# Recommender forward pass: embedding lookup, field-interaction layer, three-layer MLP tower

A Trainium2 kernel in raw Bass, and a series of changes to it. Each change is traced through the code, then its result is given.

The batch of 2048 rows is handled as `NH` = 8 chunks of 256 rows, with five steps per chunk. Small tables are looked up by one-hot matmuls: the vector engine builds planes in `onehot`, the tensor engine sums three bf16 parts of each table in `o_bank`, and `keep_rows` reduces them into `e`; the other fields come by gathers from the GPSIMD queue. The scalar engine spreads `e` into `e_cols`, the tensor engine transposes it into `win_bank`, the vector engine multiplies it by `x0` into `prod`, and the tensor engine contracts that with `m_w` into `z_bank` and feeds the tower through `t_bank`. There is no automatic scheduling: every engine runs a fixed program, and counting semaphores such as `hot_used`, `e_spread`, `t_emptied` and `table_split` order the engines against each other.

## The inputs

The reference program's inputs, by name, type and shape:

~~~text
dense_ctx: float32 [2048, 16]
ids: int32 [2048, 16]
tbl_0: float32 [12500, 16]
tbl_1: float32 [1250, 16]
tbl_2: float32 [1250, 16]
tbl_3: float32 [125000, 16]
tbl_4: float32 [1000, 16]
tbl_5: float32 [1250, 16]
tbl_6: float32 [12500, 16]
tbl_7: float32 [1000, 16]
tbl_8: float32 [12500, 16]
tbl_9: float32 [125000, 16]
tbl_10: float32 [1000, 16]
tbl_11: float32 [12500, 16]
tbl_12: float32 [1250, 16]
tbl_13: float32 [1000, 16]
tbl_14: float32 [125000, 16]
tbl_15: float32 [1000, 16]
r_x0: float32 [2048, 39, 16]
W_top1: float32 [272, 512]
b_top1: float32 [512]
W_top2: float32 [512, 256]
b_top2: float32 [256]
W_top3: float32 [256, 1]
L0_rec_w: float32 [16, 16, 16]
L0_rec_alpha: float32 [624, 16]
L0_rec_hv: float32 [16, 16, 1]
~~~

## The kernel

This version passes the check below.

~~~python
from contextlib import ExitStack
import concourse.bass as bass
from concourse import mybir
B, F, S, D, K = 2048, 39, 16, 16, 16
P = 128
HB = 256
NH = B // HB
CH = 2 * HB
NCH = B // CH
UNITS = 2 * ((F + 7) // 8)
BT = CH // P
NT = B // P
FT = (F + 7) // 8
HP = D // 2
QH = HP // 2
CW = 8
ZW = 2 * K
H1, H2 = 512, 256
VOCAB = [12500, 1250, 1250, 125000, 1000, 1250, 12500, 1000, 12500, 125000, 1000, 12500, 1250, 1000, 125000, 1000]
TP = 125
HOT = [4, 1, 2, 5, 12, 7, 10, 13, 15]
N_FIRST = 4
N_LAST = 7
KT = {f: VOCAB[f] // TP for f in HOT}
KT_AT = {f: sum(KT[g] for g in HOT[:n]) for n, f in enumerate(HOT)}
KT_ALL = sum(KT.values())
PACKS = [HOT[:N_FIRST], HOT[N_FIRST:]]
TABLE_LOADS = [[(0, 112), (112, TP)], [(0, TP)]]
PACK_K = [sum(KT[f] for f in pack) for pack in PACKS]
SIZES = [(0, 1, 8), (1, 5, 10), (5, 9, 8)]
assert all(KT[f] == size for lo, hi, size in SIZES for f in HOT[lo:hi])
SIZE_OF = {f: n for n, (lo, hi, _) in enumerate(SIZES) for f in HOT[lo:hi]}
SUMS = [[1, 2, 4, 5], [7, 10, 13, 12, 15]]
SUM_RUNS = [[(0, 2, 2, 3)], [(0, 3, 1, 3), (3, 2, 1, 3)]]
LAST_RUNS = [SUM_RUNS[0], [(0, 2, 1, 3), (3, 1, 1, 1)]]
SUM_W = 5 * D
def end_hot(n):
    return N_LAST if n == NH - 1 else len(HOT)
def hot_with(k, lo, hi):
    having = [j for j in range(lo, hi) if KT[HOT[j]] > k]
    assert having == list(range(having[0], having[-1] + 1))
    return having[0], having[-1] + 1
UH = FT
UNIT_OF = [0, 1, 4, 2, 3]
FILL_OF = [0, 0, 1, 2, 2]
FILL_STEPS = [[0, 1], [2], [3, 4]]
FILL_BLOCKS = [[0, 1], [4], [2, 3]]
X_TILES = 3
STEP_TILE = [0, 0, 1, 2, 2]
LAST_STEP = [1, 2, 4]
TILE_LOADS = [1, 2, 1]
TILE_ROWS = [32, 16, 32]
TILE_AT = [0, 64, 32]
X_ROWS = sum(TILE_ROWS)
NX = 5
NPROD = 4
NPLANE = 9
Y_TILES, QT = 4, 32
GATHERED = [[[f for f in fs if f not in HOT[:end_hot(n)]] for fs in ([0, 1, 2, 3, 4, 5, 6], [13, 14, 15], [7, 8, 9, 10, 11, 12])] for n in range(NH)]
FILL_PACK = [max([p for p, pack in enumerate(PACKS[:2]) for f in pack if f < top]) for top in (7, 16, 16)]
def _windows():
    found = []
    for ft in range(FT):
        fs = range(8 * ft, min(8 * ft + 8, F))
        found.append(next((base, inner) for base in range(S * D) for inner in range(4, 9)
                          if all(0 <= 256 * f // F - (base + 13 * (f % 8 // 2) + inner * (f % 2))
                                 and (256 * f + 255) // F - (base + 13 * (f % 8 // 2) + inner * (f % 2)) < CW
                                 for f in fs)))
    return found
WINDOWS = _windows()
def window_start(f):
    base, inner = WINDOWS[f // 8]
    return base + 13 * (f % 8 // 2) + inner * (f % 2)
EC = max(window_start(f) for f in range(8 * FT)) + CW
assert max(window_start(f) for f in range(16)) + CW <= 7 * D and min(window_start(f) for f in range(32, F)) >= 13 * D
AT_IDENT, AT_H_MASK, AT_K_MASK, AT_ROW = 0, P, 3 * P, 3 * P + K
N_CONSTS = AT_ROW + len(SIZES)
STEPS = UH * NH
BEFORE = -1
PLANES = {}
for _lo, _hi in [(0, N_FIRST), (N_FIRST, len(HOT))]:
    for _k in range(max(KT[f] for f in HOT[_lo:_hi])):
        PLANES.setdefault(BEFORE, []).append((0, *hot_with(_k, _lo, _hi), _k))
PLANES[0] = [PLANES[BEFORE].pop()]
KEEPS = {}
for _n in range(1, NH):
    _steps = range(1, 3) if _n == 1 else range(4, 7) if _n == 2 else range(7, 11) if _n == 3 else range(UH * (_n - 1) - 4, UH * (_n - 1) + 1)
    _most = max(KT.values())
    for _k in range(_most):
        PLANES.setdefault(_steps[_k * len(_steps) // _most], []).append((_n, *hot_with(_k, 0, end_hot(_n)), _k))
    KEEPS[_steps[-1] + (1 if _n == 1 else 2)] = _n
ALL_PLANES = [plane for s in sorted(PLANES) for plane in PLANES[s]]
PLANE_AT = {(n, lo, k): at for at, (n, lo, hi, k) in enumerate(ALL_PLANES)}
PLANES_BY = {n: max(at for at, plane in enumerate(ALL_PLANES) if plane[0] == n) + 1 for n in range(NH)}
FIRST_PLANES = sum(n == 0 and lo < N_FIRST for n, lo, hi, k in ALL_PLANES)
def kept_at(n, p):
    return p + 1 if n == 0 else n + 2
PE_IDS = 4
JOBS = {BEFORE: [("ids", n, j) for n in range(2) for j in range(0, len(HOT), 2)]}
for _n in range(2, PE_IDS):
    for _j in range(0, len(HOT), 2):
        JOBS.setdefault(2 * _n - 3 + _j // 5, []).append(("ids", _n, _j))
FIRST_JOBS = N_FIRST // 2
IDS_JOBS = (len(HOT) + 1) // 2
for _n in range(NH):
    for _t, _job in [(0, ("l1", _n, 0)), (1, ("l1", _n, 1)), (2, ("l2", _n, 0)), (4, ("l2", _n, 1)), (5, ("l3", _n, 0))]:
        JOBS.setdefault(min(UH * (_n + 1) + _t, STEPS), []).append(_job)
for _s in range(UH, STEPS + 1):
    JOBS.get(_s, []).sort(key=lambda job: job[1])
ALL_JOBS = [job for s in sorted(JOBS) for job in JOBS[s]]
JOB_AT = {job: n for n, job in enumerate(ALL_JOBS)}
def last_ids(n):
    return max(JOB_AT[job] for job in JOB_AT if job[:2] == ("ids", n))
IDLE_TURNS = {(0, 1): 4, (0, 2): 10, (1, 0): 10}
CONTRACTS = {2: [0, 1], 3: [2], 4: [3], 5: [4]}
for _n in range(1, NH):
    CONTRACTS[UH * _n + 3] = [UH * _n, UH * _n + 1, UH * _n + 2]
    CONTRACTS[UH * _n + 5] = [UH * _n + 3, UH * _n + 4]
GATHERS_AFTER = [-1, 1, 2]
IDS_REL = {UH * (n - 1) - 7: n for n in range(PE_IDS, NH)}
def x0_loads(tile):
    return sum(TILE_LOADS[was % X_TILES] for was in range(tile % NX, tile + 1, NX))
CB = 8
CW1, CX = H1 // CB, B // CB
def program(nc, t):
    fp32, bf16, fp16, i32 = mybir.dt.float32, mybir.dt.bfloat16, mybir.dt.float16, mybir.dt.int32
    ALU, ACT = mybir.AluOpType, mybir.ActivationFunctionType
    AX = mybir.AxisListType
    ctx = ExitStack()
    with ctx:
        def sb(name, shape, dt):
            return ctx.enter_context(nc.sbuf_tensor(name, shape, dt))
        def sem(name):
            return ctx.enter_context(nc.semaphore(name))
        banks = [ctx.enter_context(nc.psum_tensor(f"bank{n}", [P, 512], fp32)) for n in range(8)]
        win_bank, o_bank, z_bank, t_bank = banks[0:3], banks[3:5], banks[5], banks[6:8]
        consts = sb("consts", [P, N_CONSTS], fp32)
        ident = consts[:, AT_IDENT:AT_IDENT + P]
        h8_mask = consts[:, AT_H_MASK:AT_H_MASK + 2]
        h4_mask = sb("h4_mask", [P, 2], fp32)
        k_mask = consts[:, AT_K_MASK:AT_K_MASK + K]
        alpha = sb("alpha", [P, FT, K], fp32)
        row_of = sb("row_of", [P, len(SIZES)], fp32)
        id8 = sb("id8", [len(HOT), len(HOT)], fp32)
        alpha_r = sb("alpha_r", [P, 2, FT, K], fp32)
        alpha_p = sb("alpha_p", [P, FT, 3, 3 * K], bf16)
        w_hv = sb("w_hv", [P, 2, D + 1], fp32)
        v_dk = sb("v_dk", [P, 2, D], fp32)
        v_diag = sb("v_diag", [P, 2, 2 * P], fp32)
        m_w = sb("m_w", [P, UH, 2 * P], fp32)
        table = sb("table", [TP, KT_ALL, D], fp32)
        parts = sb("parts", [TP, KT_ALL, 3, D], bf16)
        ids_all = sb("ids_all", [P, NT, S], i32)
        ids_half = sb("ids_half", [len(HOT), B], fp16)
        pick = sb("pick", [len(HOT), len(HOT)], fp16)
        ids_b = sb("ids_b", [P, 2, len(HOT), HB], fp16)
        onehot = sb("onehot", [TP, NPLANE, len(HOT), HB], bf16)
        e = sb("e", [P, NT, EC], fp32)
        e_cols = sb("e_cols", [P, 2, 2, UH * P], fp32)
        x0 = sb("x0", [P, NX, HP * HB], fp32)
        warm = sb("warm", [P, 2], fp32)
        prod = sb("prod", [P, NPROD, HP * HB], fp32)
        spare = prod[:].rearrange("p a c -> p (a c)")
        n_win = FT * D // 2 * P // 2
        at_win = 2 * HP * HB
        windows_c = spare[:, at_win:at_win + n_win].bitcast(bf16).rearrange("p (g d c) -> p g d c", g=FT, d=D // 2)
        assert at_win + n_win <= NPROD * HP * HB
        first_rest = [prod[0:TP, 1, n * PACK_K[0] * D:(n + 1) * PACK_K[0] * D].rearrange("p (k d) -> p k d", d=D) for n in range(2)]
        zeros = sb("zeros", [P, 512], bf16)
        neg_ident = sb("neg_ident", [TP, TP], bf16)
        tower = sb("tower", [P, 10 * HB], fp32)
        h1 = tower[:, 0:4 * HB].rearrange("p (a c) -> p a c", a=H1 // P)
        h2 = tower[:, 4 * HB:6 * HB].rearrange("p (a c) -> p a c", a=H2 // P)
        z_t = tower[:, 6 * HB:10 * HB].rearrange("p (n a c) -> p n a c", n=2, a=2)
        ids_hot = tower[0:len(HOT), 0:B].bitcast(i32)
        ab_t = tower[:, 0:2 * FT * P].rearrange("p (s m) -> p s m", s=2)
        ctx_x = sb("ctx_x", [32 + D, B], fp32)
        ctx_w = sb("ctx_w", [32 + D, H1], fp32)
        w1_z = sb("w1_z", [P, 2, H1], fp32)
        w2 = sb("w2", [P, H1 // P, H2], fp32)
        b_w3 = sb("b_w3", [P, (H1 + 2 * H2) // P], fp32)
        b1, b2, w3 = b_w3[:, 0:H1 // P], b_w3[:, H1 // P:(H1 + H2) // P], b_w3[:, (H1 + H2) // P:]
        w3_col = sb("w3_col", [P, H2 // P, QT], fp32)
        y_rows = sb("y_rows", [P, 2, HB // Y_TILES], fp32)
        in_ids = sem("in_ids")
        in_ids_0 = sem("in_ids_0")
        in_ids_hot = sem("in_ids_hot")
        in_row = sem("in_row")
        in_id8 = sem("in_id8")
        ids_stored = sem("ids_stored")
        in_ids_b = {n: sem(f"in_ids_b_{n}") for n in range(PE_IDS, NH)}
        ids_rel = sem("ids_rel")
        w3_cleared = sem("w3_cleared")
        w3_set = sem("w3_set")
        pick_made = sem("pick_made")
        in_h4 = sem("in_h4")
        in_consts = sem("in_consts")
        in_w_hv = sem("in_w_hv")
        in_alpha = sem("in_alpha")
        in_win = [sem(f"in_win_{n}") for n in range(2)]
        in_table = [sem(f"in_table_{p}") for p in range(2)]
        in_tower = sem("in_tower")
        in_b_w3 = sem("in_b_w3")
        in_ctx = sem("in_ctx")
        in_x0 = [sem(f"in_x0_{slot}") for slot in range(NX)]
        gathered = [[sem(f"gathered_{n}_{j}") for j in range(3)] for n in range(NH)]
        y_stored = [sem(f"y_stored_{n}") for n in range(2)]
        warm_set = sem("warm_set")
        ids_cast = sem("ids_cast")
        padded = sem("padded")
        v_made = sem("v_made")
        v_spread = sem("v_spread")
        alpha_split = sem("alpha_split")
        alpha_rest = sem("alpha_rest")
        table_split = sem("table_split")
        neg_made = sem("neg_made")
        table_rest = sem("table_rest")
        first_left = sem("first_left")
        zeros_set = sem("zeros_set")
        ab_summed = sem("ab_summed")
        alpha_cleared = sem("alpha_cleared")
        ab_t_kept = sem("ab_t_kept")
        m_summed = sem("m_summed")
        m_kept = sem("m_kept")
        hot_made = sem("hot_made")
        hot_used = sem("hot_used")
        rows_kept = sem("rows_kept")
        e_spread = sem("e_spread")
        win_turned = sem("win_turned")
        prod_made = sem("prod_made")
        z_summed = sem("z_summed")
        z_kept = sem("z_kept")
        t_filled = sem("t_filled")
        t_emptied = sem("t_emptied")
        N_TOWER_LOADS, N_CTX_LOADS = 2, 4
        block = ctx.enter_context(nc.Block())
        ab_bank = [win_bank[1], win_bank[1], win_bank[2], win_bank[2], win_bank[2]]
        M_SUMS = [([4], win_bank[1]), ([0, 1], z_bank), ([2, 3], win_bank[2])]
        ab_at, in_bank = [0, P, 0, P, 2 * P], [2, 2, 5, 5, 5]
        _first_k = KT[HOT[N_FIRST]]
        TABLES_LEFT = [(slice(KT_AT[HOT[N_FIRST]], KT_AT[HOT[N_FIRST]] + _first_k), o_bank[1][0:TP, 0:_first_k * D].rearrange("p (k d) -> p k d", d=D)),
                       (slice(KT_AT[HOT[N_FIRST + 1]], KT_ALL), z_bank[0:TP, 0:(PACK_K[1] - _first_k) * D].rearrange("p (k d) -> p k d", d=D))]
        def fill_at(n, j):
            return 3 * n + j
        ids_rows = t["ids_half"].rearrange("s b -> (s b)")[0:len(HOT) * B].rearrange("(n f b) -> n f b", n=NH, b=HB)
        @block.sync
        def _(sp):
            def load_x0(tile):
                n, j = divmod(tile, X_TILES)
                row = n * X_ROWS + TILE_AT[j]
                if tile >= NX:
                    was_n, was_j = divmod(tile - NX, X_TILES)
                    sp.wait_ge(prod_made, was_n * UH + LAST_STEP[was_j] + 1)
                loads = TILE_LOADS[j]
                for i in range(loads):
                    sp.dma_start(x0[i:P:loads, tile % NX, :], t["x0"][row:row + TILE_ROWS[j], :].unsqueeze(1).to_broadcast(
                        [TILE_ROWS[j], P // (TILE_ROWS[j] * loads), HP * HB])).then_inc(in_x0[tile % NX], 16)
            def load_table(p):
                for f in PACKS[p]:
                    rows = t[f"tbl_{f}"].rearrange("(r k) d -> r (k d)", r=TP)
                    for lo, hi in TABLE_LOADS[p]:
                        sp.dma_start(table[lo:hi, KT_AT[f]:KT_AT[f] + KT[f], :].rearrange("r k d -> r (k d)"), rows[lo:hi, :]
                                     ).then_inc(in_table[p], 16)
            def load_ids(n):
                sp.wait_ge(hot_made, PLANES_BY[n - 2])
                sp.dma_start(ids_b[:, n % 2, :, :].rearrange("p f b -> p (f b)"), ids_rows[n].rearrange("f b -> (f b)").unsqueeze(0)
                             .to_broadcast([P, len(HOT) * HB])).then_inc(in_ids_b[n], 16)
            def load_ctx():
                rows = t["w1_ctx"].rearrange("(r a) c -> r a c", a=CB)
                for at in (0, 32):
                    sp.dma_start(ctx_x[at:at + D, :].rearrange("r (a c) -> r a c", a=CB), rows[:, :, CW1:]).then_inc(in_ctx, 16)
                    sp.dma_start(ctx_w[at:at + D, :].rearrange("r (a c) -> r a c", a=CB), rows[:, :, 0:CW1]).then_inc(in_ctx, 16)
            def store_y(n):
                sp.wait_ge(t_emptied, JOB_AT["l3", n, 0] + 1)
                sp.dma_start(t["out"][n].rearrange("(q b) -> q b", q=Y_TILES), y_rows[0:P:QT, n % 2, :]).then_inc(y_stored[n % 2], 16)
            ids = t["ids"].rearrange("(t p) f -> p t f", p=P)
            sp.dma_start(ids_all[:, 0:2, :], ids[:, 0:2, :]).then_inc(in_ids_0, 16)
            load_table(0)
            sp.dma_start(consts[:], t["consts"]).then_inc(in_consts, 16)
            sp.dma_start(w_hv[:], t["w_hv"].rearrange("(a p) h -> p a h", p=P)).then_inc(in_w_hv, 16)
            load_table(1)
            load_x0(0)
            sp.dma_start(ids_all[:, 2:, :], ids[:, 2:, :]).then_inc(in_ids, 16)
            sp.dma_start(h4_mask[:], t["consts"][0:P:2, AT_H_MASK:AT_H_MASK + 2].unsqueeze(0).to_broadcast([2, P // 2, 2])).then_inc(in_h4, 16)
            sp.wait_ge(gathered[0][0], 16 * 2 * len(GATHERED[0][0]))
            load_x0(1)
            sp.wait_ge(gathered[0][1], 16 * 2 * len(GATHERED[0][1]))
            load_x0(2)
            sp.wait_ge(gathered[0][2], 16 * 2 * len(GATHERED[0][2]))
            sp.dma_start(b_w3[:], t["b_w3"]).then_inc(in_b_w3, 16)
            load_x0(3)
            sp.wait_ge(prod_made, 2)
            load_ctx()
            sp.dma_start(w1_z[:], t["w1_z"].rearrange("(a p) n -> p a n", p=P)).then_inc(in_tower, 16)
            sp.wait_ge(prod_made, 4)
            load_x0(4)
            sp.dma_start(w2[:], t["w2"].rearrange("(a p) n -> p a n", p=P)).then_inc(in_tower, 16)
            sp.wait_ge(ids_cast, 2)
            sp.dma_start(ids_rows.rearrange("n f b -> f n b"), ids_half[:].rearrange("f (n b) -> f n b", b=HB)).then_inc(ids_stored, 16)
            sp.wait_ge(ids_stored, 16)
            for tile in range(NX, X_TILES * NH):
                if tile % X_TILES == 0 and PE_IDS - 1 <= tile // X_TILES < NH - 1:
                    load_ids(tile // X_TILES + 1)
                load_x0(tile)
                if tile >= 4 * X_TILES and tile % X_TILES == 0:
                    store_y(tile // X_TILES - 4)
            for n in range(NH - 4, NH):
                store_y(n)
            for n in range(2):
                sp.wait_ge(y_stored[n], 16 * NH // 2)
        @block.gpsimd
        def _(pool):
            pool.wait_ge(in_ids_0, 16)
            for n in range(NH):
                if n == 1:
                    pool.wait_ge(in_ids, 16)
                for j in range(3):
                    if UH * (n - 1) + GATHERS_AFTER[j] > 0:
                        pool.wait_ge(prod_made, UH * (n - 1) + GATHERS_AFTER[j])
                    for f in GATHERED[n][j]:
                        for tile in range(2 * n, 2 * n + 2):
                            nc.gpsimd.indirect_dma_start(
                                out=e[:, tile, f * D:(f + 1) * D], out_offset=None, in_=t[f"tbl_{f}"][:, :],
                                in_offset=bass.IndirectOffsetOnAxis(ap=ids_all[:, tile, f:f + 1], axis=0)
                            ).then_inc(gathered[n][j], 16)
        @block.vector
        def _(dve):
            def make_plane(n, lo, hi, k):
                if k == 0 and n == 0 and lo == 0:
                    dve.wait_ge(t_emptied, FIRST_JOBS)
                elif k == 0 and n < PE_IDS:
                    dve.wait_ge(t_emptied, last_ids(n) + 1)
                elif k == 0:
                    dve.wait_ge(ids_rel, n - PE_IDS + 1)
                at = PLANE_AT[n, lo, k]
                if at >= NPLANE:
                    dve.wait_ge(hot_used, at - NPLANE + 1)
                nc.vector.tensor_scalar(onehot[:, at % NPLANE, lo:hi, :], ids_b[0:TP, n % 2, lo:hi, :],
                                        float(k), None, ALU.is_equal).then_inc(hot_made, 1)
            def keep_rows(n, packs):
                dve.wait_ge(hot_used, FIRST_PLANES if (n, packs) == (0, [0]) else PLANES_BY[n])
                for p in packs:
                    for first, places, fields, apart in (SUM_RUNS if n < NH - 1 else LAST_RUNS)[p]:
                        src = bass.AP(o_bank[p], first * D, [[512, P], [3 * SUM_W, 2], [fields * D, places], [1, fields * D], [SUM_W, 3]])
                        dst = bass.AP(e, 2 * n * EC + SUMS[p][first] * D, [[NT * EC, P], [EC, 2], [apart * D, places], [1, fields * D]])
                        made = nc.vector.tensor_reduce(dst, src, AX.X, ALU.add)
                made.then_inc(rows_kept, 1)
            def split_off(n):
                ks = slice(0, PACK_K[0])
                dve.wait_ge(table_split, n + 1)
                nc.vector.tensor_tensor(first_rest[n], table[:, ks, :] if n == 0 else first_rest[0], parts[:, ks, n, :],
                                        ALU.subtract).then_inc(first_left, 1)
            nc.vector.memset(zeros[:], 0.0).then_inc(zeros_set, 1)
            nc.vector.memset(warm[:], 0.0).then_inc(warm_set, 1)
            nc.vector.memset(e[:, :, S * D:], 0.0).then_inc(padded, 1)
            nc.vector.memset(w3_col[:], 0.0).then_inc(w3_cleared, 1)
            nc.vector.memset(alpha_p[:], 0.0).then_inc(alpha_cleared, 1)
            dve.wait_ge(in_id8, 16)
            nc.vector.tensor_copy(pick[:], id8[:]).then_inc(pick_made, 1)
            dve.wait_ge(in_ids_hot, 16)
            nc.vector.tensor_scalar(ids_half[:, 0:HB], ids_hot[:, 0:HB], 2048.0, None, ALU.min).then_inc(ids_cast, 1)
            nc.vector.tensor_scalar(ids_half[:, HB:], ids_hot[:, HB:], 2048.0, None, ALU.min).then_inc(ids_cast, 1)
            dve.wait_ge(in_alpha, 16)
            dve.wait_ge(alpha_cleared, 1)
            for n in range(3):
                src = alpha[:] if n == 0 else alpha_r[:, n - 1, :, :]
                if n > 0:
                    dve.wait_ge(alpha_rest, n)
                nc.vector.tensor_copy(alpha_p[:, :, n, K:2 * K], src).then_inc(alpha_split, 1)
                if n < 2:
                    dve.wait_ge(alpha_split, n + 1)
                    nc.vector.tensor_tensor(alpha_r[:, n, :, :], src, alpha_p[:, :, n, K:2 * K], ALU.subtract).then_inc(alpha_rest, 1)
            for n, plane in enumerate(PLANES[BEFORE][:FIRST_PLANES]):
                make_plane(*plane)
                if n in (1, 3):
                    split_off(n // 2)
                elif n == 4:
                    dve.wait_ge(in_consts, 16)
                    nc.vector.tensor_scalar(neg_ident[:], ident[0:TP, 0:TP], -1.0, None, ALU.mult).then_inc(neg_made, 1)
            dve.wait_ge(v_made, 1)
            for a in range(2):
                made = nc.vector.tensor_tensor(
                    v_diag[:, a, :].rearrange("p (g k h) -> p g k h", g=HP, k=K),
                    v_dk[:, a, :].rearrange("p (g h) -> p g h", g=HP).unsqueeze(2).to_broadcast([P, HP, K, 2]),
                    k_mask.unsqueeze(1).unsqueeze(3).to_broadcast([P, HP, K, 2]), ALU.mult)
            made.then_inc(v_spread, 1)
            for n, plane in enumerate(PLANES[BEFORE][FIRST_PLANES:]):
                if n == 2:
                    keep_rows(0, [0])
                make_plane(*plane)
            def multiply(s):
                n, g = divmod(s, UH)
                tile = n * X_TILES + STEP_TILE[g]
                j = FILL_OF[g]
                dve.wait_ge(in_x0[tile % NX], 16 * x0_loads(tile))
                dve.wait_ge(win_turned, fill_at(n, j) + 1)
                if s >= NPROD:
                    dve.wait_ge(z_summed, s - NPROD + 1)
                elif s == 1:
                    dve.wait_ge(table_split, 3)
                elif s > 1:
                    dve.wait_ge(ab_summed, FT - 3 + s)
                at = FILL_STEPS[j].index(g) * HB
                nc.vector.tensor_tensor(
                    prod[:, s % NPROD, :].rearrange("p (q b) -> p q b", q=HP), x0[:, tile % NX, :].rearrange("p (q b) -> p q b", q=HP),
                    win_bank[j][:, at:at + HB].unsqueeze(1).to_broadcast([P, HP, HB]), ALU.mult).then_inc(prod_made, 1)
            for s in range(STEPS):
                multiply(s)
                if s in KEEPS:
                    keep_rows(KEEPS[s], [0, 1])
                if s == 1:
                    keep_rows(0, [1])
                for plane in PLANES.get(s, []):
                    make_plane(*plane)
                if s == 4:
                    dve.wait_ge(in_b_w3, 16)
                    dve.wait_ge(w3_cleared, 1)
                    nc.vector.tensor_copy(w3_col[:, :, 0:1], w3.unsqueeze(2)).then_inc(w3_set, 1)
        @block.scalar
        def _(act):
            def empty(job):
                kind, n, m = job
                src = t_bank[JOB_AT[job] % 2]
                act.wait_ge(t_filled, JOB_AT[job] + 1)
                if kind == "ids":
                    if n >= 2 and m == 0:
                        act.wait_ge(hot_made, PLANES_BY[n - 2])
                    hi = min(m + 2, len(HOT))
                    for row, (first, end, _) in enumerate(SIZES):
                        cols = range(max(m, first), min(hi, end))
                        if len(cols) > 0:
                            made = nc.scalar.activation(ids_b[0:TP, n % 2, cols[0]:cols[-1] + 1, :].rearrange("p f b -> p (f b)"),
                                                        src[0:TP, (cols[0] - m) * HB:(cols[-1] + 1 - m) * HB],
                                                        ACT.Identity, bias=row_of[0:TP, row:row + 1])
                elif kind == "l1":
                    for i in range(2):
                        block = m + 2 * i
                        made = nc.scalar.activation(h1[:, block, :], src[:, i * HB:(i + 1) * HB], ACT.Relu, bias=b1[:, block:block + 1])
                elif kind == "l2":
                    made = nc.scalar.activation(h2[:, m, :], src[:, 0:HB], ACT.Relu, bias=b2[:, m:m + 1])
                else:
                    if n >= 2:
                        act.wait_ge(y_stored[n % 2], 16 * (n // 2))
                    made = nc.scalar.copy(y_rows[:, n % 2, :], src[:, 0:HB // Y_TILES])
                made.then_inc(t_emptied, 1)
            def spread_e(n, j):
                act.wait_ge(rows_kept, kept_at(n, FILL_PACK[j]))
                for i in range(j + 1):
                    act.wait_ge(gathered[n][i], 16 * 2 * len(GATHERED[n][i]))
                if n >= 2:
                    act.wait_ge(win_turned, fill_at(n - 2, j) + 1)
                if n == 0 and j == 1:
                    act.wait_ge(padded, 1)
                for ft in FILL_BLOCKS[j]:
                    base, inner = WINDOWS[ft]
                    for lo in range(2):
                        src = bass.AP(e, 2 * n * EC + base + inner * lo, [[NT * EC, P], [EC, 2], [13, 4], [0, 2], [1, CW]])
                        dst = bass.AP(e_cols, n % 2 * 2 * UH * P + ft * P + 2 * CW * lo,
                                      [[4 * UH * P, P], [UH * P, 2], [4 * CW, 4], [CW, 2], [1, CW]])
                        made = nc.scalar.copy(dst, src)
                made.then_inc(e_spread, 1)
            def take_row_off(n):
                act.wait_ge(in_ids_b[n], 16)
                for row, (lo, hi, _) in enumerate(SIZES):
                    if lo < end_hot(n):
                        ids = ids_b[0:TP, n % 2, lo:min(hi, end_hot(n)), :]
                        made = nc.scalar.activation(ids, ids, ACT.Identity, bias=row_of[0:TP, row:row + 1])
                made.then_inc(ids_rel, 1)
            def keep_ab(ft):
                act.wait_ge(ab_summed, in_bank[ft])
                if ft == 0:
                    act.wait_ge(ids_cast, 2)
                src = ab_bank[ft][:, ab_at[ft]:ab_at[ft] + P].rearrange("p (s m c) -> p s m c", s=2, c=CW)
                for a in range(2):
                    made = nc.scalar.copy(ab_t[:, :, ft * P:(ft + 1) * P].rearrange("p s (m h c) -> p s m h c", h=2, c=CW)[:, a],
                                          src[:, a].unsqueeze(2).to_broadcast([P, 8, 2, CW]))
                made.then_inc(ab_t_kept, 1)
            def keep_part(p, n):
                ks = slice(KT_AT[PACKS[p][0]], KT_AT[PACKS[p][0]] + PACK_K[p])
                if n == 0:
                    act.wait_ge(in_table[p], 16 * len(TABLE_LOADS[p]) * len(PACKS[p]))
                else:
                    act.wait_ge([first_left, table_rest][p], n)
                for ks, left in [(ks, table[:, ks, :])] if n == 0 else [(ks, first_rest[n - 1])] if p == 0 else TABLES_LEFT:
                    made = nc.scalar.copy(parts[:, ks, n, :], left)
                made.then_inc(table_split, 1)
            def keep_z(n):
                act.wait_ge(z_summed, UH * (n + 1))
                nc.scalar.copy(z_t[:, n % 2, :, :].rearrange("p a c -> p (a c)"), z_bank[:]).then_inc(z_kept, 1)
            def cut_m(n, mask):
                units, bank = M_SUMS[n]
                act.wait_ge(m_summed, n + 1)
                for h in range(2):
                    made = nc.scalar.activation(
                        m_w[:, units[0]:units[-1] + 1, :].rearrange("p u (a h) -> p (u a) h", h=2)[:, :, h],
                        bank[:, 0:len(units) * 2 * P].rearrange("p (a h) -> p a h", h=2)[:, :, h], ACT.Copy, scale=mask[:, h:h + 1])
                made.then_inc(m_kept, 1)
            act.dma_start(ids_hot, t["ids_t"][0:len(HOT), :]).then_inc(in_ids_hot, 16)
            act.dma_start(id8[:], t["consts"][0:len(HOT), 0:len(HOT)]).then_inc(in_id8, 16)
            act.dma_start(row_of[:], t["consts"][:, AT_ROW:AT_ROW + len(SIZES)]).then_inc(in_row, 16)
            act.dma_start(alpha[:], t["alpha"].rearrange("(g p) k -> p g k", p=P)).then_inc(in_alpha, 16)
            act.wait_ge(warm_set, 1)
            nc.scalar.activation(warm[:, 1:2], warm[:, 0:1], ACT.Identity)
            act.dma_start(windows_c[:, 0:2], t["windows_c"][:, 0:2].bitcast(bf16)).then_inc(in_win[0], 16)
            act.dma_start(windows_c[:, 2:], t["windows_c"][:, 2:].bitcast(bf16)).then_inc(in_win[1], 16)
            act.wait_ge(in_row, 16)
            for job in JOBS[BEFORE][:FIRST_JOBS]:
                empty(job)
            keep_part(0, 0)
            for job in JOBS[BEFORE][FIRST_JOBS:IDS_JOBS - 1]:
                empty(job)
            keep_part(0, 1)
            empty(JOBS[BEFORE][IDS_JOBS - 1])
            act.wait_ge(in_w_hv, 16)
            for a in range(2):
                made = nc.scalar.activation(v_dk[:, a, :], w_hv[:, a, 0:D], ACT.Copy, scale=w_hv[:, a, D:D + 1])
            made.then_inc(v_made, 1)
            keep_part(0, 2)
            for ft in range(FT):
                keep_ab(ft)
            keep_part(1, 0)
            spread_e(0, 0)
            keep_part(1, 1)
            act.wait_ge(in_consts, 16)
            act.wait_ge(in_h4, 16)
            cut_m(0, h8_mask)
            empty(JOBS[BEFORE][IDS_JOBS])
            keep_part(1, 2)
            cut_m(1, h4_mask[:])
            for job in JOBS[BEFORE][IDS_JOBS + 1:IDS_JOBS + 3]:
                empty(job)
            cut_m(2, h4_mask[:])
            for job in JOBS[BEFORE][IDS_JOBS + 3:]:
                empty(job)
            for s in range(STEPS):
                n, g = divmod(s, UH)
                jobs = JOBS.get(s, [])
                if g == 0 and n > 1:
                    empty(jobs[0])
                    jobs = jobs[1:]
                if g == 0 and n > 0:
                    keep_z(n - 1)
                if g in (0, 1):
                    spread_e(n, g + 1)
                elif g == 3 and n + 1 < NH:
                    spread_e(n + 1, 0)
                if s == UH:
                    act.wait_ge(in_b_w3, 16)
                for job in jobs:
                    empty(job)
                if s in IDS_REL:
                    take_row_off(IDS_REL[s])
            empty(JOBS[STEPS][0])
            keep_z(NH - 1)
            for job in JOBS[STEPS][1:]:
                empty(job)
        @block.tensor
        def _(pe):
            def fill_t(job):
                kind, n, m = job
                at = JOB_AT[job]
                out = t_bank[at % 2]
                if at >= 2:
                    pe.wait_ge(t_emptied, at if kind == "l1" and m == 0 else at - 1)
                if kind == "ids":
                    pe.wait_ge(ids_cast, 1 if n == 0 else 2)
                    for f in range(m, min(m + 2, len(HOT))):
                        made = nc.tensor.matmul(out[0:TP, (f - m) * HB:(f - m + 1) * HB], pick[:, f:f + 1].to_broadcast([len(HOT), TP]),
                                                ids_half[:, n * HB:(n + 1) * HB], start=True, stop=True)
                elif kind == "l1":
                    if m == 0:
                        for block in range(H1 // P):
                            rows = slice(32 * (block % 2), 32 * (block % 2) + D)
                            nc.tensor.matmul(t_bank[(at + block) % 2][:, block // 2 * HB:(block // 2 + 1) * HB],
                                             ctx_w[rows, block * P:(block + 1) * P], ctx_x[rows, n * HB:(n + 1) * HB],
                                             start=block < 2, stop=False, skip_group_check=True)
                        pe.wait_ge(z_kept, n + 1)
                    for i in range(2):
                        w = slice((m + 2 * i) * P, (m + 2 * i + 1) * P)
                        for a in range(2):
                            made = nc.tensor.matmul(out[:, i * HB:(i + 1) * HB], w1_z[:, a, w], z_t[:, n % 2, a, :],
                                                    start=False, stop=a == 1, skip_group_check=True)
                elif kind == "l2":
                    for k in (0, 2, 1, 3):
                        if m == 0:
                            pe.wait_ge(t_emptied, JOB_AT["l1", n, k % 2] + 1)
                        made = nc.tensor.matmul(out[:, 0:HB], w2[:, k, m * P:(m + 1) * P], h1[:, k, :], start=k == 0, stop=k == 3)
                else:
                    yw = HB // Y_TILES
                    if n == 0:
                        pe.wait_ge(w3_set, 1)
                    for k in range(H2 // P):
                        pe.wait_ge(t_emptied, JOB_AT["l2", n, k] + 1)
                        for q in range(Y_TILES):
                            made = nc.tensor.matmul(out[q * QT:(q + 1) * QT, 0:yw], w3_col[:, k, :], h2[:, k, q * yw:(q + 1) * yw],
                                                    start=k == 0, stop=k == H2 // P - 1)
                made.then_inc(t_filled, 1)
            def pick_rows(n, lo, hi, k):
                pe.wait_ge(hot_made, PLANE_AT[n, lo, k] + 1)
                if k == 0 and n > 0:
                    pe.wait_ge(rows_kept, kept_at(n - 1, 1))
                for j in range(lo, hi):
                    f = HOT[j]
                    p = 0 if f in SUMS[0] else 1
                    at = SUMS[p].index(f)
                    for bt in range(2):
                        out = o_bank[p][:, bt * 3 * SUM_W:(bt + 1) * 3 * SUM_W].rearrange("p (s f d) -> p s f d", s=3, d=D)[:, :, at, :]
                        made = nc.tensor.matmul(out, onehot[:, PLANE_AT[n, lo, k] % NPLANE, j, bt * P:(bt + 1) * P],
                                                parts[:, KT_AT[f] + k, :, :],
                                                start=k == 0 and bt == 0 and f == next(g for g in HOT[lo:hi] if g in SUMS[p]), stop=k == KT[f] - 1, skip_group_check=True)
                made.then_inc(hot_used, 1)
            def rest_sums(n):
                if n == 0:
                    pe.wait_ge(in_table[1], 16 * len(TABLE_LOADS[1]) * len(PACKS[1]))
                    pe.wait_ge(neg_made, 1)
                    for ks, left in TABLES_LEFT:
                        nc.tensor.matmul(left, ident[0:TP, 0:TP], table[:, ks, :], start=True, stop=False, skip_group_check=True)
                pe.wait_ge(table_split, 3 + n + 1)
                for ks, left in TABLES_LEFT:
                    made = nc.tensor.matmul(left, neg_ident[:], parts[:, ks, n, :], start=False, stop=True, skip_group_check=True)
                made.then_inc(table_rest, 1)
            def turn_windows(n, j):
                if n == 0 and j > 0:
                    pe.wait_ge(m_kept, 1 if j == 1 else 3)
                if n > 0:
                    pe.wait_ge(prod_made, UH * (n - 1) + FILL_STEPS[j][-1] + 1)
                for _ in range(IDLE_TURNS.get((n, j), 0)):
                    nc.tensor.transpose(win_bank[j][:, 0:P], ident, ident)
                pe.wait_ge(e_spread, fill_at(n, j) + 1)
                at = FILL_BLOCKS[j][0] * P
                for i in range(len(FILL_STEPS[j])):
                    for bt in range(2):
                        if len(FILL_STEPS[j]) == 2:
                            src = e_cols[:, n % 2, bt, at + i:at + 2 * P:2]
                        else:
                            src = e_cols[:, n % 2, bt, at:at + P]
                        made = nc.tensor.transpose(win_bank[j][:, i * HB + bt * P:i * HB + (bt + 1) * P], src, ident)
                made.then_inc(win_turned, 1)
            def contract(s):
                n, g = divmod(s, UH)
                if g == 0 and n > 0:
                    pe.wait_ge(z_kept, n)
                if n == 0 and g in (0, 3):
                    pe.wait_ge(m_kept, 2 if g == 0 else 3)
                pe.wait_ge(prod_made, s + 1)
                for hp in range(HP):
                    a, q = divmod(hp, QH)
                    made = nc.tensor.matmul(z_bank[q * ZW:(q + 1) * ZW, a * HB:(a + 1) * HB], m_w[:, UNIT_OF[g], hp * ZW:(hp + 1) * ZW],
                                            prod[:, s % NPROD, hp * HB:(hp + 1) * HB], start=g == 0 and a == 0, stop=g == UH - 1,
                                            skip_group_check=True)
                made.then_inc(z_summed, 1)
            def sum_ab(ft):
                for part in range(3):
                    for odd in range(2):
                        for q in range(QH):
                            made = nc.tensor.matmul(
                                ab_bank[ft][q * 2 * K:(q + 1) * 2 * K, ab_at[ft]:ab_at[ft] + P],
                                alpha_p[:, ft, part, (1 - odd) * K:(3 - odd) * K], windows_c[:, ft, 2 * q + odd, :],
                                start=part == 0 and odd == 0 and ab_at[ft] == 0, stop=part == 2 and odd == 1, skip_group_check=True)
                made.then_inc(ab_summed, 1)
            def sum_m(n):
                units, bank = M_SUMS[n]
                for i, g in enumerate(units):
                    for a in range(2):
                        if g < 4:
                            w = ab_t[:, a, g // 2 * 2 * P + g % 2:(g // 2 + 1) * 2 * P:2]
                        else:
                            w = ab_t[:, a, 4 * P:]
                        made = nc.tensor.matmul(bank[:, i * 2 * P:(i + 1) * 2 * P], w, v_diag[:, a, :], start=a == 0, stop=a == 1)
                made.then_inc(m_summed, 1)
            pe.wait_ge(zeros_set, 1)
            for _ in range(6):
                nc.tensor.matmul(win_bank[0][:], zeros[:, 0:P], zeros[:], start=True, stop=True)
            pe.wait_ge(pick_made, 1)
            for job in JOBS[BEFORE][:IDS_JOBS]:
                fill_t(job)
            pe.wait_ge(alpha_split, 3)
            pe.wait_ge(in_win[0], 16)
            sum_ab(0)
            sum_ab(1)
            pe.wait_ge(in_win[1], 16)
            for ft in range(2, FT):
                sum_ab(ft)
            pe.wait_ge(table_split, 3)
            for plane in PLANES[BEFORE][:FIRST_PLANES]:
                pick_rows(*plane)
            pe.wait_ge(in_consts, 16)
            rest_sums(0)
            pe.wait_ge(v_spread, 1)
            pe.wait_ge(ab_t_kept, FT)
            sum_m(0)
            turn_windows(0, 0)
            rest_sums(1)
            fill_t(JOBS[BEFORE][IDS_JOBS])
            pe.wait_ge(table_split, 6)
            for plane in PLANES[BEFORE][FIRST_PLANES:]:
                pick_rows(*plane)
            sum_m(1)
            for job in JOBS[BEFORE][IDS_JOBS + 1:IDS_JOBS + 3]:
                fill_t(job)
            sum_m(2)
            for plane in PLANES[0]:
                pick_rows(*plane)
            for job in JOBS[BEFORE][IDS_JOBS + 3:]:
                fill_t(job)
            for s in range(STEPS):
                n, g = divmod(s, UH)
                if s == 2:
                    for unit in CONTRACTS[2]:
                        contract(unit)
                    for plane in PLANES[1]:
                        pick_rows(*plane)
                if s == 4:
                    for unit in CONTRACTS[4]:
                        contract(unit)
                if s == 1 or g == 2:
                    turn_windows(n, g)
                elif g == 4 and n + 1 < NH:
                    turn_windows(n + 1, 0)
                planes = PLANES.get(s - 1, []) if s > 2 else []
                units = CONTRACTS.get(s, []) if s not in (0, 2, 4) else []
                if s == UH * (NH - 1):
                    contract(units[0])
                    units = units[1:]
                for job in JOBS.get(s, []):
                    if job[0] == "l3":
                        fill_t(job)
                for unit in units:
                    contract(unit)
                if g in (1, 3):
                    for plane in planes:
                        pick_rows(*plane)
                if s == UH:
                    pe.wait_ge(in_ctx, 16 * N_CTX_LOADS)
                    pe.wait_ge(in_tower, 16 * N_TOWER_LOADS)
                for job in JOBS.get(s, []):
                    if job[0] != "l3":
                        fill_t(job)
                if g == 0 and n > 0:
                    turn_windows(n, 1)
                if g not in (1, 3):
                    for plane in planes:
                        pick_rows(*plane)
            contract(CONTRACTS[STEPS][0])
            fill_t(JOBS[STEPS][0])
            contract(CONTRACTS[STEPS][1])
            for job in JOBS[STEPS][1:]:
                fill_t(job)
def _constants():
    import numpy as np
    part = np.arange(P)
    windows_c = np.zeros((P, FT, D // 2, 2, 8, CW), np.uint16)
    for f in range(F):
        for g in range(256):
            j, d = divmod(g, D)
            windows_c[(f % 8) * 16 + j, f // 8, d // 2, d % 2, f % 8, (256 * f + g) // F - window_start(f)] = 0x3F80
    h_mask = ((part[:, None] // CW) % 2 == np.arange(2 * P)[None, :] % 2).astype(np.float32)
    k_mask = (part[:, None] % K == np.arange(K)[None, :]).astype(np.float32)
    first_row = -part[:, None] * np.array([size for _, _, size in SIZES], np.float32)
    return {"windows_c": windows_c.reshape(P, FT, D // 2, P),
            "consts": np.concatenate([np.eye(P, dtype=np.float32), h_mask, k_mask, first_row], axis=1, dtype=np.float32)}
def kernel(**inputs):
    import numpy as np
    import concourse.bacc as bacc
    from concourse.bass_utils import run_bass_kernel_spmd
    a = {name: np.asarray(value) for name, value in inputs.items()}
    w1 = a["W_top1"]
    x0 = np.concatenate([a["r_x0"], np.zeros((B, 8 * FT - F, D), np.float32)], axis=1)
    x0 = x0.reshape(2 * NCH, HB, FT, 8, HP, 2).transpose(0, 2, 3, 5, 4, 1)
    arrays = _constants()
    arrays.update({f"tbl_{f}": a[f"tbl_{f}"] for f in range(S)})
    arrays.update({
        "ids": a["ids"], "ids_t": a["ids"].T[HOT + [f for f in range(S) if f not in HOT]],
        "x0": x0.reshape(NCH * UNITS * 2 * CW, HP * HB),
        "alpha": np.concatenate([a["L0_rec_alpha"], np.zeros((P * FT - S * F, K), np.float32)]),
        "w_hv": np.concatenate([a["L0_rec_w"].transpose(2, 0, 1), a["L0_rec_hv"].transpose(1, 0, 2)], axis=2)
                .reshape(D // 2, 2, K, D + 1).transpose(1, 0, 2, 3).reshape(D * K, D + 1),
        "w1_z": w1[0:K * D].reshape(K, HP, 2, H1).transpose(1, 0, 2, 3).reshape(K * D, H1),
        "w1_ctx": np.concatenate([w1[K * D:].reshape(P, CW1), a["dense_ctx"].T.reshape(P, CX)], axis=1), "w2": a["W_top2"],
        "b_w3": np.concatenate([a["b_top1"].reshape(H1 // P, P), a["b_top2"].reshape(H2 // P, P),
                                a["W_top3"].reshape(H2 // P, P)]).T,
    })
    arrays = {f"{name}_dram": np.ascontiguousarray(value) for name, value in arrays.items()}
    nc = bacc.Bacc("TRN2", target_bir_lowering=False, num_devices=1)
    t = {name.removesuffix("_dram"): nc.dram_tensor(name, value.shape, mybir.dt.from_np(value.dtype), kind="ExternalInput").ap()
         for name, value in arrays.items()}
    t["ids_half"] = nc.dram_tensor("ids_half_dram", (S, B), mybir.dt.float16).ap()
    t["w1_ctx_parts"] = nc.dram_tensor("w1_ctx_parts_dram", (3, D, CB, CW1 + CX), mybir.dt.bfloat16).ap()
    out = nc.dram_tensor("out_dram", (B, 1), mybir.dt.float32, kind="ExternalOutput").ap()
    t["out"] = out.rearrange("(c b) o -> c (b o)", c=2 * NCH)
    program(nc, t)
    return run_bass_kernel_spmd(nc, [arrays], core_ids=[0]).results[0]["out_dram"]
~~~

## The check

Each version is built for the chip and then run in the instruction-level simulator with its race detector on. The run must end, and the outputs must be finite and agree with the reference within bounds. A version can fail by a data race (a PSUM bank conflict among them), a semaphore race, a deadlock, NaN or inf, wrong values, a read of memory that it has not written, or a refusal by the build. The simulator fills memory that was never written with NaN and refuses most reads of bytes that still belong to an earlier tile.

## Change 1, to the kernel above

~~~diff
--- before.py
+++ after.py
@@ -501,16 +501,13 @@
             act.dma_start(alpha[:], t["alpha"].rearrange("(g p) k -> p g k", p=P)).then_inc(in_alpha, 16)
             act.wait_ge(warm_set, 1)
             nc.scalar.activation(warm[:, 1:2], warm[:, 0:1], ACT.Identity)
+            act.wait_ge(in_row, 16)
+            for job in JOBS[BEFORE][:IDS_JOBS]:
+                empty(job)
+            keep_part(0, 0)
             act.dma_start(windows_c[:, 0:2], t["windows_c"][:, 0:2].bitcast(bf16)).then_inc(in_win[0], 16)
             act.dma_start(windows_c[:, 2:], t["windows_c"][:, 2:].bitcast(bf16)).then_inc(in_win[1], 16)
-            act.wait_ge(in_row, 16)
-            for job in JOBS[BEFORE][:FIRST_JOBS]:
-                empty(job)
-            keep_part(0, 0)
-            for job in JOBS[BEFORE][FIRST_JOBS:IDS_JOBS - 1]:
-                empty(job)
             keep_part(0, 1)
-            empty(JOBS[BEFORE][IDS_JOBS - 1])
             act.wait_ge(in_w_hv, 16)
             for a in range(2):
                 made = nc.scalar.activation(v_dk[:, a, :], w_hv[:, a, 0:D], ACT.Copy, scale=w_hv[:, a, D:D + 1])
~~~

The scalar engine now empties all five first `ids` jobs and runs `keep_part(0, 0)` before issuing the two `windows_c` loads, with `keep_part(0, 1)` after them. Two things are to be checked: whether everything the scalar engine waits for ahead of those loads can complete without `in_win`, and whether the counts of `t_emptied` and `table_split` still mean what `make_plane`, `fill_t` and `split_off` take them to mean.

Ahead of the two loads the scalar engine now also waits for `in_row`, for `t_filled` 1 to 5 and, in `keep_part(0, 0)`, for `in_table[0]` at 16 * 2 * 4 = 128. The loads behind `in_row`, `in_ids_hot` and `in_id8` are issued at its top, and the last two let the vector engine give `pick_made` and `ids_cast`. The tensor engine fills the five jobs before its first wait on `in_win[0]`, and job `at` waits only for `ids_cast` and, from `at` = 2 on, for `t_emptied` at `at - 1`, the job two back. `load_table(0)` issues its eight loads without a wait. The loads are therefore reached without `in_win`.

The jobs are still emptied in order 0 to 4, so `t_emptied` 2 still covers places 0 to 3 of `HOT` for `make_plane`, and 5 covers all nine. `keep_part` still runs as (0, 0), (0, 1), (0, 2), so `split_off(0)` sees `table_split` 1 and returns the `first_left` 1 that `keep_part(0, 1)` needs.

`windows_c` starts at slot 2 of `prod`, past `first_rest` in slot 1, and `multiply` enters slots 2 and 3 only after `ab_summed` 4 and 5.

Verdict: it passes the check.

Result: the version passed the check.

## Change 2, to the kernel above

~~~diff
--- before.py
+++ after.py
@@ -174,8 +174,8 @@
         z_t = tower[:, 6 * HB:10 * HB].rearrange("p (n a c) -> p n a c", n=2, a=2)
         ids_hot = tower[0:len(HOT), 0:B].bitcast(i32)
         ab_t = tower[:, 0:2 * FT * P].rearrange("p (s m) -> p s m", s=2)
-        ctx_x = sb("ctx_x", [32 + D, B], fp32)
-        ctx_w = sb("ctx_w", [32 + D, H1], fp32)
+        ctx_x = sb("ctx_x", [3 * 32 + D, B], fp32)
+        ctx_w = sb("ctx_w", [3 * 32 + D, H1], fp32)
         w1_z = sb("w1_z", [P, 2, H1], fp32)
         w2 = sb("w2", [P, H1 // P, H2], fp32)
         b_w3 = sb("b_w3", [P, (H1 + 2 * H2) // P], fp32)
@@ -232,7 +232,7 @@
         z_kept = sem("z_kept")
         t_filled = sem("t_filled")
         t_emptied = sem("t_emptied")
-        N_TOWER_LOADS, N_CTX_LOADS = 2, 4
+        N_TOWER_LOADS, N_CTX_LOADS = 2, 8
         block = ctx.enter_context(nc.Block())
         ab_bank = [win_bank[1], win_bank[1], win_bank[2], win_bank[2], win_bank[2]]
         M_SUMS = [([4], win_bank[1]), ([0, 1], z_bank), ([2, 3], win_bank[2])]
@@ -267,7 +267,7 @@
                              .to_broadcast([P, len(HOT) * HB])).then_inc(in_ids_b[n], 16)
             def load_ctx():
                 rows = t["w1_ctx"].rearrange("(r a) c -> r a c", a=CB)
-                for at in (0, 32):
+                for at in range(0, P, 32):
                     sp.dma_start(ctx_x[at:at + D, :].rearrange("r (a c) -> r a c", a=CB), rows[:, :, CW1:]).then_inc(in_ctx, 16)
                     sp.dma_start(ctx_w[at:at + D, :].rearrange("r (a c) -> r a c", a=CB), rows[:, :, 0:CW1]).then_inc(in_ctx, 16)
             def store_y(n):
@@ -674,6 +674,9 @@
             pe.wait_ge(pick_made, 1)
             for job in JOBS[BEFORE][:IDS_JOBS]:
                 fill_t(job)
+            pe.wait_ge(table_split, 3)
+            for plane in PLANES[BEFORE][:FIRST_PLANES]:
+                pick_rows(*plane)
             pe.wait_ge(alpha_split, 3)
             pe.wait_ge(in_win[0], 16)
             sum_ab(0)
~~~

The change loads `ctx_x` and `ctx_w` at four partition offsets instead of two, and adds a `pick_rows` loop over the first planes before `sum_ab(0)`, keeping the later loop. Two things are to be checked: whether `hot_used` counts one increment per entry of `ALL_PLANES`, as `make_plane` and `keep_rows` assume, and whether `onehot` holds the intended plane, with no concurrent rewrite, at every `pick_rows` read.

Each `pick_rows` ends with `made.then_inc(hot_used, 1)`, and both loops cover the same `FIRST_PLANES` = 10 planes. `hot_used` therefore reaches 20 with no plane from index 10 on picked, although `keep_rows(0, [1])` takes 20 to mean all of chunk 0.

`onehot` has `NPLANE` = 9 slots. Plane 9 enters slot 0 once `hot_used` is 1 and writes places 1 to 3 of `HOT`, so the second loop finds foreign rows there under plane 0's name. Its first matmul reads place 0, which plane 9 leaves alone, so that fault comes one place later.

That first matmul already writes `o_bank[0]`. The first loop's ten increments release `keep_rows(0, [0])`, which reads `o_bank[0]`. In `pick_rows` the wait on `rows_kept` stands under `n > 0`, and the waits between the loops, `alpha_split`, `in_win` and `table_split` 3, do not follow from that read. The tensor write and the vector read are unordered on one bank, which the Trainium skill's page "PSUM — Partial Sum Buffer" lists as a collision.

Verdict: it fails with a data race.

Result: the version failed with a data race.

~~~text
PsumBankConflict: PSUM bank conflict (core 0): PE WRITE(bank3) and the earlier DVE READ(bank3) both use PSUM bank 3, partitions 0-31, and nothing orders them: the earlier instruction is DVE instruction #31 and engine PE is only synchronized with DVE instructions through #26. Two engines may not access one 2048-byte PSUM bank within the same 32-partition quadrant at the same time, reads included and whether or not their bytes overlap (here partitions 0-127 on DVE and 0-127 on PE): the bank is one single-ported RAM per partition and the hardware does not arbitrate. On trn2 the NEFF runs to completion and NRT reports TRAINIUM_NC_ERROR_TYPE_PSUM_COLLISION (NRT_EXEC_COMPLETED_WITH_ERR, code 1004), a colliding read can return corrupted data and a colliding Activation or DVE write is mostly dropped; measured for every pairing of a PE write, an Activation read or write and a DVE read or write in one block, clean across quadrants and across banks. Order the two with a semaphore wait, or put them on different banks. (neuron-cc's scheduler fences such pairs, in a pass concourse does not run; Tile serializes the accesses to each PSUM bank.)
[cut]
~~~

## Change 3, on top of change 1

~~~diff
--- before.py
+++ after.py
@@ -174,8 +174,8 @@
         z_t = tower[:, 6 * HB:10 * HB].rearrange("p (n a c) -> p n a c", n=2, a=2)
         ids_hot = tower[0:len(HOT), 0:B].bitcast(i32)
         ab_t = tower[:, 0:2 * FT * P].rearrange("p (s m) -> p s m", s=2)
-        ctx_x = sb("ctx_x", [32 + D, B], fp32)
-        ctx_w = sb("ctx_w", [32 + D, H1], fp32)
+        ctx_x = sb("ctx_x", [3 * 32 + D, B], fp32)
+        ctx_w = sb("ctx_w", [3 * 32 + D, H1], fp32)
         w1_z = sb("w1_z", [P, 2, H1], fp32)
         w2 = sb("w2", [P, H1 // P, H2], fp32)
         b_w3 = sb("b_w3", [P, (H1 + 2 * H2) // P], fp32)
@@ -232,7 +232,7 @@
         z_kept = sem("z_kept")
         t_filled = sem("t_filled")
         t_emptied = sem("t_emptied")
-        N_TOWER_LOADS, N_CTX_LOADS = 2, 4
+        N_TOWER_LOADS, N_CTX_LOADS = 2, 8
         block = ctx.enter_context(nc.Block())
         ab_bank = [win_bank[1], win_bank[1], win_bank[2], win_bank[2], win_bank[2]]
         M_SUMS = [([4], win_bank[1]), ([0, 1], z_bank), ([2, 3], win_bank[2])]
@@ -267,7 +267,7 @@
                              .to_broadcast([P, len(HOT) * HB])).then_inc(in_ids_b[n], 16)
             def load_ctx():
                 rows = t["w1_ctx"].rearrange("(r a) c -> r a c", a=CB)
-                for at in (0, 32):
+                for at in range(0, P, 32):
                     sp.dma_start(ctx_x[at:at + D, :].rearrange("r (a c) -> r a c", a=CB), rows[:, :, CW1:]).then_inc(in_ctx, 16)
                     sp.dma_start(ctx_w[at:at + D, :].rearrange("r (a c) -> r a c", a=CB), rows[:, :, 0:CW1]).then_inc(in_ctx, 16)
             def store_y(n):
@@ -513,10 +513,10 @@
                 made = nc.scalar.activation(v_dk[:, a, :], w_hv[:, a, 0:D], ACT.Copy, scale=w_hv[:, a, D:D + 1])
             made.then_inc(v_made, 1)
             keep_part(0, 2)
+            spread_e(0, 0)
             for ft in range(FT):
                 keep_ab(ft)
             keep_part(1, 0)
-            spread_e(0, 0)
             keep_part(1, 1)
             act.wait_ge(in_consts, 16)
             act.wait_ge(in_h4, 16)
@@ -671,6 +671,9 @@
             pe.wait_ge(pick_made, 1)
             for job in JOBS[BEFORE][:IDS_JOBS]:
                 fill_t(job)
+            pe.wait_ge(table_split, 3)
+            for plane in PLANES[BEFORE][:FIRST_PLANES]:
+                pick_rows(*plane)
             pe.wait_ge(alpha_split, 3)
             pe.wait_ge(in_win[0], 16)
             sum_ab(0)
@@ -678,26 +681,23 @@
             pe.wait_ge(in_win[1], 16)
             for ft in range(2, FT):
                 sum_ab(ft)
-            pe.wait_ge(table_split, 3)
-            for plane in PLANES[BEFORE][:FIRST_PLANES]:
-                pick_rows(*plane)
             pe.wait_ge(in_consts, 16)
+            turn_windows(0, 0)
             rest_sums(0)
             pe.wait_ge(v_spread, 1)
             pe.wait_ge(ab_t_kept, FT)
             sum_m(0)
-            turn_windows(0, 0)
             rest_sums(1)
             fill_t(JOBS[BEFORE][IDS_JOBS])
             pe.wait_ge(table_split, 6)
             for plane in PLANES[BEFORE][FIRST_PLANES:]:
                 pick_rows(*plane)
+            for plane in PLANES[0]:
+                pick_rows(*plane)
             sum_m(1)
             for job in JOBS[BEFORE][IDS_JOBS + 1:IDS_JOBS + 3]:
                 fill_t(job)
             sum_m(2)
-            for plane in PLANES[0]:
-                pick_rows(*plane)
             for job in JOBS[BEFORE][IDS_JOBS + 3:]:
                 fill_t(job)
             for s in range(STEPS):
~~~

The change loads four copies of the context rows, moves `spread_e(0, 0)` ahead of `keep_ab`, and moves the first planes' `pick_rows`, `turn_windows(0, 0)` and the `PLANES[0]` picks earlier on the tensor engine. Two things are to be checked: whether the waits on `rows_kept`, `e_spread`, `win_turned` and `hot_made` form no cycle across engines, and whether `hot_used` still rises once per plane in `ALL_PLANES` order.

`v_made` and `keep_part(0, 2)`, which brings `table_split` to 3, precede `spread_e(0, 0)` on the scalar engine. The ten first picks need that 3 and `hot_made`; they bring `hot_used` to 10, and `keep_rows(0, [0])` gives `rows_kept` 1, which frees `spread_e(0, 0)`. `e_spread` 1 frees `turn_windows(0, 0)`, while `keep_ab` needs only `ids_cast` and `ab_summed`, both raised ahead of it. `keep_part(1, 0)` then gives the `table_split` 4 of `rest_sums(0)`. `win_turned` 1 frees `multiply(0)`, after which plane 19 is made; none of this waits for `sum_m(1)`, so the `PLANES[0]` pick ahead of it gets its `hot_made` 20. There is no circle.

The picks run over planes 0 to 9, 10 to 18 and 19, each once and in `ALL_PLANES` order. Planes 10 to 18 need `hot_used` 2 to 10, plane 19 needs 11, and `keep_rows(0, [1])` needs 20, so every count keeps its meaning.

`load_ctx` issues 8 loads, 128 in all, matching `16 * N_CTX_LOADS`; its last copy ends at row 112, the height of both tensors.

Verdict: it passes the check.

Result: the version passed the check.

## Change 4, on top of change 3

~~~diff
--- before.py
+++ after.py
@@ -567,7 +567,7 @@
                 elif kind == "l1":
                     if m == 0:
                         for block in range(H1 // P):
-                            rows = slice(32 * (block % 2), 32 * (block % 2) + D)
+                            rows = slice(32 * block, 32 * block + D)
                             nc.tensor.matmul(t_bank[(at + block) % 2][:, block // 2 * HB:(block // 2 + 1) * HB],
                                              ctx_w[rows, block * P:(block + 1) * P], ctx_x[rows, n * HB:(n + 1) * HB],
                                              start=block < 2, stop=False, skip_group_check=True)
~~~

The change makes each of the four context matmuls of an `l1` job read its own copy of `ctx_w` and `ctx_x`, at partition `32 * block`. Two things are to be checked: whether blocks that share a `t_bank`, now in different row groups, write that bank safely and in the order their `start` flags require, and whether the copies at partitions 64 and 96 are fully loaded when `in_ctx` lets them be read.

Twenty `ids` jobs come first, so the first `l1` job has `at` = 20, and `t_bank[(at + block) % 2]` gives blocks 0 and 2 the bank `t_bank[0]`, columns 0 to 255 and 256 to 511, on all 128 partitions. In the version it starts from, both read rows 0 to 15. Now block 0 reads rows 0 to 15 and block 2 rows 64 to 79, two different row tiles. The wait on `t_emptied` stands before the loop and the one on `z_kept` after it, so nothing stands between the matmuls. The `start` flags need block 0 to clear the bank before block 2 writes, and matmuls do start in program order, but that does not keep the two from running together.

The copies themselves are safe: eight loads raise `in_ctx` to 128, the tensor engine waits for 128 at `s == UH`, and the last copy ends at row 112.

The Trainium skill's page "PSUM — Partial Sum Buffer" says that different row tiles may not access one bank at the same time, and counts disjoint columns no excuse. Block 2 thus collides with block 0 in `t_bank[0]`; blocks 1 and 3 repeat it in `t_bank[1]`, one matmul later.

Verdict: it fails with a data race.

Result: the version failed with a data race.

~~~text
PsumBankConflict: PSUM bank conflict (core 0): PE WRITE(bank6) and the earlier PE WRITE(bank6) both use PSUM bank 6, partitions 0-31, and nothing orders them: the earlier instruction is PE instruction #577 and engine PE is only synchronized with PE instructions through #568. PSUM collision: two Tensor Engine matmuls from different row tiles (stationary operands at SBUF partitions 0 and 64, tiling mode 32x128) write the same PSUM bank quadrant (partitions 0-127 and 0-127) without ordering. The PE array runs different row tiles of one tiling mode concurrently; on trn2 this is NRT error 1004 (PSUM_COLLISION) at 4 or more fp32 columns per matmul and silently wrong sums at 1-2 columns. Order the two with a semaphore wait, or put them on different banks. (neuron-cc's scheduler fences such pairs, in a pass concourse does not run; Tile serializes the accesses to each PSUM bank.)
[cut]
~~~

## Change 5, on top of change 1

~~~diff
--- before.py
+++ after.py
@@ -513,10 +513,10 @@
                 made = nc.scalar.activation(v_dk[:, a, :], w_hv[:, a, 0:D], ACT.Copy, scale=w_hv[:, a, D:D + 1])
             made.then_inc(v_made, 1)
             keep_part(0, 2)
+            spread_e(0, 0)
             for ft in range(FT):
                 keep_ab(ft)
             keep_part(1, 0)
-            spread_e(0, 0)
             keep_part(1, 1)
             act.wait_ge(in_consts, 16)
             act.wait_ge(in_h4, 16)
@@ -671,6 +671,9 @@
             pe.wait_ge(pick_made, 1)
             for job in JOBS[BEFORE][:IDS_JOBS]:
                 fill_t(job)
+            pe.wait_ge(table_split, 3)
+            for plane in PLANES[BEFORE][:FIRST_PLANES]:
+                pick_rows(*plane)
             pe.wait_ge(alpha_split, 3)
             pe.wait_ge(in_win[0], 16)
             sum_ab(0)
@@ -678,19 +681,18 @@
             pe.wait_ge(in_win[1], 16)
             for ft in range(2, FT):
                 sum_ab(ft)
-            pe.wait_ge(table_split, 3)
-            for plane in PLANES[BEFORE][:FIRST_PLANES]:
-                pick_rows(*plane)
             pe.wait_ge(in_consts, 16)
+            turn_windows(0, 0)
             rest_sums(0)
             pe.wait_ge(v_spread, 1)
             pe.wait_ge(ab_t_kept, FT)
             sum_m(0)
-            turn_windows(0, 0)
             rest_sums(1)
             fill_t(JOBS[BEFORE][IDS_JOBS])
             pe.wait_ge(table_split, 6)
             for plane in PLANES[BEFORE][FIRST_PLANES:]:
+                pick_rows(*plane)
+            for plane in PLANES[0]:
                 pick_rows(*plane)
             sum_m(1)
             for job in JOBS[BEFORE][IDS_JOBS + 1:IDS_JOBS + 3]:
~~~

The change moves `spread_e(0, 0)`, the first planes' `pick_rows` and `turn_windows(0, 0)` earlier, and adds a `PLANES[0]` pick loop before `sum_m(1)`, keeping the loop after `sum_m(2)`. Two things are to be checked: whether each plane's product enters `o_bank` exactly once, with one `hot_used` increment, before `keep_rows` reads it, and whether the waits on `rows_kept`, `e_spread` and `win_turned` form no cycle.

`PLANES[0]` holds one plane, (0, 4, 5, 9), index 19; its pick adds into columns of `o_bank[1]` from 48 on, with `start` false. Ten, nine and one picks bring `hot_used` to 20 at the new loop, and 20 is what `keep_rows(0, [1])` waits for before it reads `o_bank[1]`. The loop kept after `sum_m(2)` picks plane 19 again. Its `hot_made` wait of 20 is already met, `rows_kept` is awaited only under `n > 0`, and the two `fill_t` jobs in between wait on `t_emptied` and `ids_cast`. Nothing places the repeated write after the vector engine's read of that bank.

The other waits close: `table_split` 3 precedes `spread_e(0, 0)`, then come `hot_used` 10, `rows_kept` 1, `e_spread` 1, `win_turned` 1 and `multiply(0)`, in one direction.

The extra increment also lets plane 29 into slot 2 before plane 20 is picked. That is later, because plane 20 waits for `t_emptied` 10, whose last jobs are filled after the repeated pick. The unordered access to `o_bank[1]` comes first.

Verdict: it fails with a data race.

Result: the version failed with a data race.

~~~text
PsumBankConflict: PSUM bank conflict (core 0): PE WRITE(bank4) and the earlier DVE READ(bank4) both use PSUM bank 4, partitions 0-31, and nothing orders them: the earlier instruction is DVE instruction #43 and engine PE is only synchronized with DVE instructions through #40. Two engines may not access one 2048-byte PSUM bank within the same 32-partition quadrant at the same time, reads included and whether or not their bytes overlap (here partitions 0-127 on DVE and 0-127 on PE): the bank is one single-ported RAM per partition and the hardware does not arbitrate. On trn2 the NEFF runs to completion and NRT reports TRAINIUM_NC_ERROR_TYPE_PSUM_COLLISION (NRT_EXEC_COMPLETED_WITH_ERR, code 1004), a colliding read can return corrupted data and a colliding Activation or DVE write is mostly dropped; measured for every pairing of a PE write, an Activation read or write and a DVE read or write in one block, clean across quadrants and across banks. Order the two with a semaphore wait, or put them on different banks. (neuron-cc's scheduler fences such pairs, in a pass concourse does not run; Tile serializes the accesses to each PSUM bank.)
[cut]
~~~
